# Keep-warm matmuls on the tensor engine in the last batch's second-layer steps

A Trainium2 kernel in raw Bass, reviewed for correctness before it was run.

## The reference

~~~python
import numpy as np
import jax
import jax.numpy as jnp
def _softmax(x, axis=-1):
    return jax.nn.softmax(x, axis=axis)
def _gelu(x):
    return jax.nn.gelu(x, approximate=True)
def _silu(x):
    return jax.nn.silu(x)
def _sigmoid(x):
    return jax.nn.sigmoid(x)
def _layernorm(x, axis=-1, eps=1e-05):
    m = jnp.mean(x, axis=axis, keepdims=True)
    v = jnp.var(x, axis=axis, keepdims=True)
    return (x - m) / jnp.sqrt(v + eps)
def _scatter_add(tgt, idx, src, axis=0):
    return tgt.at[idx].add(src)
def _segment_sum(src, seg, n):
    return jax.ops.segment_sum(src, seg, n)
kernel_name = 'mk_adaln_d2_jaxref_r8_d86b5f'
def setup_inputs(seed: int=0):
    np.random.seed(seed)
    _w = jnp.asarray
    def _L0_attn_setup():
        import jax, jax.numpy as jnp
        import numpy as np
        HIDDEN = 128
        N_HEAD = 16
        HEAD_DIM = HIDDEN // N_HEAD
        def _rope(q, k):
            S, D = (q.shape[-2], q.shape[-1])
            pos = jnp.arange(S, dtype=jnp.float32)[:, None]
            ids = jnp.arange(D // 2, dtype=jnp.float32)
            theta = jnp.power(jnp.float32(10000.0), 2.0 * ids / D)
            ang = pos / theta
            sin = jnp.repeat(jnp.sin(ang), 2, axis=-1)
            cos = jnp.repeat(jnp.cos(ang), 2, axis=-1)
            def rot(t):
                t2 = jnp.stack([-t[..., 1::2], t[..., 0::2]], axis=-1).reshape(t.shape)
                return t * cos + t2 * sin
            return (rot(q), rot(k))
        key = jax.random.key(seed)
        k1, k2, k3 = jax.random.split(key, 3)
        B, S = (4, 256)
        x = jax.random.normal(k1, (B, S, HIDDEN), dtype=jnp.float32)
        w_qkv = jax.random.normal(k2, (3 * HIDDEN, HIDDEN), dtype=jnp.float32) * HIDDEN ** (-0.5)
        w_out = jax.random.normal(k3, (HIDDEN, HIDDEN), dtype=jnp.float32) * HIDDEN ** (-0.5)
        return {'x': x, 'w_qkv': w_qkv, 'w_out': w_out}
    _L0_attn_in = _L0_attn_setup()
    def _L0_ffn_setup():
        import jax, jax.numpy as jnp
        import numpy as np
        NUM_EXPERTS = 8
        TOP_K = 2
        key = jax.random.key(seed)
        ks = jax.random.split(key, 5)
        B, L, E, H, N = (2, 256, 128, 256, NUM_EXPERTS)
        return {'x': jax.random.normal(ks[0], (B, L, E), dtype=jnp.float32), 'gate_kernel': jax.random.normal(ks[1], (E, N), dtype=jnp.float32) / np.sqrt(E), 'w0_kernel': jax.random.normal(ks[2], (N, E, H), dtype=jnp.float32) / np.sqrt(E), 'w1_kernel': jax.random.normal(ks[3], (N, E, H), dtype=jnp.float32) / np.sqrt(E), 'wo_kernel': jax.random.normal(ks[4], (N, H, E), dtype=jnp.float32) / np.sqrt(H)}
    _L0_ffn_in = _L0_ffn_setup()
    _L0_c = _w((lambda *s: np.random.randn(*s).astype(np.float32) * 0.05)(8, 128))
    _L0_wmod = _w((lambda *s: np.random.randn(*s).astype(np.float32) * 0.05)(128, 6 * 128) * 128 ** (-0.5))
    def _L1_attn_setup():
        import jax, jax.numpy as jnp
        import numpy as np
        DIM = 128
        HIDDEN = 256
        QK_DIM = 256
        LN_EPS = 1e-05
        key = jax.random.key(seed)
        ks = jax.random.split(key, 10)
        B, N = (4, 512)
        s = 0.02
        return {'x': jax.random.normal(ks[0], (B, N, DIM), dtype=jnp.float32), 'ln_g': jnp.ones((DIM,), jnp.float32), 'ln_b': jnp.zeros((DIM,), jnp.float32), 'W_hidden': jax.random.normal(ks[1], (DIM, HIDDEN * 2), jnp.float32) * s, 'b_hidden': jnp.zeros((HIDDEN * 2,), jnp.float32), 'W_qk': jax.random.normal(ks[2], (DIM, QK_DIM), jnp.float32) * s, 'b_qk': jnp.zeros((QK_DIM,), jnp.float32), 'os_gamma': jax.random.normal(ks[3], (2, QK_DIM), jnp.float32) * s, 'os_beta': jnp.zeros((2, QK_DIM), jnp.float32), 'W_out': jax.random.normal(ks[4], (HIDDEN, DIM), jnp.float32) * s, 'b_out': jnp.zeros((DIM,), jnp.float32)}
    _L1_attn_in = _L1_attn_setup()
    def _L1_ffn_setup():
        import jax, jax.numpy as jnp
        import numpy as np
        NUM_EXPERTS = 8
        D_MODEL = 128
        D_FF = 512
        BATCH, SEQ = (2, 512)
        key = jax.random.key(seed)
        k_x, k_w1, k_w2 = jax.random.split(key, 3)
        x = jax.random.normal(k_x, (BATCH, SEQ, D_MODEL), dtype=jnp.float32)
        w1 = jax.random.normal(k_w1, (NUM_EXPERTS, D_MODEL, D_FF), dtype=jnp.float32) * (1.0 / np.sqrt(D_MODEL))
        b1 = jnp.zeros((NUM_EXPERTS, D_FF), dtype=jnp.float32)
        w2 = jax.random.normal(k_w2, (NUM_EXPERTS, D_FF, D_MODEL), dtype=jnp.float32) * (1.0 / np.sqrt(D_FF))
        b2 = jnp.zeros((NUM_EXPERTS, D_MODEL), dtype=jnp.float32)
        return {'x': x, 'w1': w1, 'b1': b1, 'w2': w2, 'b2': b2}
    _L1_ffn_in = _L1_ffn_setup()
    _L1_c = _w((lambda *s: np.random.randn(*s).astype(np.float32) * 0.05)(8, 128))
    _L1_wmod = _w((lambda *s: np.random.randn(*s).astype(np.float32) * 0.05)(128, 6 * 128) * 128 ** (-0.5))
    _d = {'L0_attn_x': _L0_attn_in['x'], 'L0_attn_w_qkv': _L0_attn_in['w_qkv'], 'L0_attn_w_out': _L0_attn_in['w_out'], 'L0_ffn_gate_kernel': _L0_ffn_in['gate_kernel'], 'L0_ffn_w0_kernel': _L0_ffn_in['w0_kernel'], 'L0_ffn_w1_kernel': _L0_ffn_in['w1_kernel'], 'L0_ffn_wo_kernel': _L0_ffn_in['wo_kernel'], 'L0_c': _L0_c, 'L0_wmod': _L0_wmod, 'L1_attn_ln_g': _L1_attn_in['ln_g'], 'L1_attn_ln_b': _L1_attn_in['ln_b'], 'L1_attn_W_hidden': _L1_attn_in['W_hidden'], 'L1_attn_b_hidden': _L1_attn_in['b_hidden'], 'L1_attn_W_qk': _L1_attn_in['W_qk'], 'L1_attn_b_qk': _L1_attn_in['b_qk'], 'L1_attn_os_gamma': _L1_attn_in['os_gamma'], 'L1_attn_os_beta': _L1_attn_in['os_beta'], 'L1_attn_W_out': _L1_attn_in['W_out'], 'L1_attn_b_out': _L1_attn_in['b_out'], 'L1_ffn_w1': _L1_ffn_in['w1'], 'L1_ffn_b1': _L1_ffn_in['b1'], 'L1_ffn_w2': _L1_ffn_in['w2'], 'L1_ffn_b2': _L1_ffn_in['b2'], 'L1_c': _L1_c, 'L1_wmod': _L1_wmod}
    _x0 = _d['L0_attn_x']
    _d['L0_attn_x'] = jax.random.normal(jax.random.fold_in(jax.random.key(seed), 1), (8, 512, 128), dtype=_x0.dtype)
    del _x0
    return _d
def reference(L0_attn_x, L0_attn_w_qkv, L0_attn_w_out, L0_ffn_gate_kernel, L0_ffn_w0_kernel, L0_ffn_w1_kernel, L0_ffn_wo_kernel, L0_c, L0_wmod, L1_attn_ln_g, L1_attn_ln_b, L1_attn_W_hidden, L1_attn_b_hidden, L1_attn_W_qk, L1_attn_b_qk, L1_attn_os_gamma, L1_attn_os_beta, L1_attn_W_out, L1_attn_b_out, L1_ffn_w1, L1_ffn_b1, L1_ffn_w2, L1_ffn_b2, L1_c, L1_wmod):
    def _L0_attn_ref(x, w_qkv, w_out):
        import jax, jax.numpy as jnp
        import numpy as np
        HIDDEN = 128
        N_HEAD = 16
        HEAD_DIM = HIDDEN // N_HEAD
        def _rope(q, k):
            S, D = (q.shape[-2], q.shape[-1])
            pos = jnp.arange(S, dtype=jnp.float32)[:, None]
            ids = jnp.arange(D // 2, dtype=jnp.float32)
            theta = jnp.power(jnp.float32(10000.0), 2.0 * ids / D)
            ang = pos / theta
            sin = jnp.repeat(jnp.sin(ang), 2, axis=-1)
            cos = jnp.repeat(jnp.cos(ang), 2, axis=-1)
            def rot(t):
                t2 = jnp.stack([-t[..., 1::2], t[..., 0::2]], axis=-1).reshape(t.shape)
                return t * cos + t2 * sin
            return (rot(q), rot(k))
        B, S, _ = x.shape
        qkv = jnp.einsum('bsd,ed->bse', x, w_qkv)
        qkv = qkv.reshape(B, S, N_HEAD, 3 * HEAD_DIM).transpose(0, 2, 1, 3)
        q, k, v = jnp.split(qkv, 3, axis=-1)
        q, k = _rope(q, k)
        scores = jnp.einsum('bhqd,bhkd->bhqk', q, k)
        probs = jax.nn.softmax(scores, axis=-1)
        out = jnp.einsum('bhqk,bhkd->bhqd', probs, v)
        out = out.transpose(0, 2, 1, 3).reshape(B, S, HIDDEN)
        return jnp.einsum('bsd,ed->bse', out, w_out)
    def _L0_ffn_ref(x, gate_kernel, w0_kernel, w1_kernel, wo_kernel):
        import jax, jax.numpy as jnp
        import numpy as np
        NUM_EXPERTS = 8
        TOP_K = 2
        B, L, E = x.shape
        gate_logits = jnp.einsum('ble,en->bln', x, gate_kernel)
        top_k_weights, top_k_indices = jax.lax.top_k(gate_logits, TOP_K)
        softmax_probs = jax.nn.softmax(top_k_weights.astype(jnp.float32), axis=-1)
        weights = jnp.zeros_like(gate_logits)
        b_idx = jnp.arange(B)[:, None, None]
        l_idx = jnp.arange(L)[:, None]
        weights = weights.at[b_idx, l_idx, top_k_indices].set(softmax_probs)
        layer_w0 = jnp.einsum('ble,neh->blnh', x, w0_kernel)
        layer_w1 = jnp.einsum('ble,neh->blnh', x, w1_kernel)
        layer_mult = jax.nn.silu(layer_w0) * layer_w1
        intermediate = jnp.einsum('blnh,nhe->blne', layer_mult, wo_kernel)
        output = jnp.einsum('blne,bln->ble', intermediate, weights)
        return output
    def _L1_attn_ref(x, ln_g, ln_b, W_hidden, b_hidden, W_qk, b_qk, os_gamma, os_beta, W_out, b_out):
        import jax, jax.numpy as jnp
        import numpy as np
        DIM = 128
        HIDDEN = 256
        QK_DIM = 256
        LN_EPS = 1e-05
        seq_len = x.shape[-2]
        mu = jnp.mean(x, axis=-1, keepdims=True)
        var = jnp.mean(jnp.square(x - mu), axis=-1, keepdims=True)
        normed = (x - mu) * jax.lax.rsqrt(var + LN_EPS) * ln_g + ln_b
        h = jax.nn.silu(normed @ W_hidden + b_hidden)
        v, gate = (h[..., :HIDDEN], h[..., HIDDEN:])
        qk = jax.nn.silu(normed @ W_qk + b_qk)
        q = qk * os_gamma[0] + os_beta[0]
        k = qk * os_gamma[1] + os_beta[1]
        sim = jnp.einsum('bid,biD->bdD', q, k) / seq_len
        attn = jax.nn.softmax(sim, axis=-1)
        out = v * jnp.sum(attn, axis=-1)[:, None, :]
        out = out * gate
        out = out @ W_out + b_out
        return out + x
    def _L1_ffn_ref(x, w1, b1, w2, b2):
        import jax, jax.numpy as jnp
        import numpy as np
        NUM_EXPERTS = 8
        D_MODEL = 128
        D_FF = 512
        BATCH, SEQ = (2, 512)
        B, S, D = x.shape
        E = w1.shape[0]
        T = B * S // E
        tokens = x.reshape(E, T, D)
        h = jnp.einsum('etd,edf->etf', tokens, w1) + b1[:, None, :]
        h = jax.nn.gelu(h)
        y = jnp.einsum('etf,efd->etd', h, w2) + b2[:, None, :]
        return y.reshape(B, S, D)
    x = L0_attn_x
    mod = (_silu(L0_c) @ L0_wmod).reshape(L0_c.shape[0], 6, 1, -1)
    sa, ca, ga, sb, cb, gb = (mod[:, 0], mod[:, 1], mod[:, 2], mod[:, 3], mod[:, 4], mod[:, 5])
    ga = (2 * (ga >= 0) - 1) * jnp.maximum(jnp.abs(ga), 0.25)
    gb = (2 * (gb >= 0) - 1) * jnp.maximum(jnp.abs(gb), 0.25)
    h = _layernorm(x, axis=-1) * (1 + ca) + sa
    x = x + ga * _L0_attn_ref(h, L0_attn_w_qkv, L0_attn_w_out)
    h = _layernorm(x, axis=-1) * (1 + cb) + sb
    x = x + gb * _L0_ffn_ref(h, L0_ffn_gate_kernel, L0_ffn_w0_kernel, L0_ffn_w1_kernel, L0_ffn_wo_kernel)
    mod = (_silu(L1_c) @ L1_wmod).reshape(L1_c.shape[0], 6, 1, -1)
    sa, ca, ga, sb, cb, gb = (mod[:, 0], mod[:, 1], mod[:, 2], mod[:, 3], mod[:, 4], mod[:, 5])
    ga = (2 * (ga >= 0) - 1) * jnp.maximum(jnp.abs(ga), 0.25)
    gb = (2 * (gb >= 0) - 1) * jnp.maximum(jnp.abs(gb), 0.25)
    h = _layernorm(x, axis=-1) * (1 + ca) + sa
    x = x + ga * _L1_attn_ref(h, L1_attn_ln_g, L1_attn_ln_b, L1_attn_W_hidden, L1_attn_b_hidden, L1_attn_W_qk, L1_attn_b_qk, L1_attn_os_gamma, L1_attn_os_beta, L1_attn_W_out, L1_attn_b_out)
    h = _layernorm(x, axis=-1) * (1 + cb) + sb
    x = x + gb * _L1_ffn_ref(h, L1_ffn_w1, L1_ffn_b1, L1_ffn_w2, L1_ffn_b2)
    return x
_drawn_inputs = setup_inputs
def setup_inputs(seed=0):
    import zlib
    import numpy as np
    out = dict(_drawn_inputs(seed))
    spreads = {'L1_attn_ln_g': (1.0, 0.6),
     'L1_attn_ln_b': (0.0, 0.8),
     'L1_attn_b_hidden': (0.0, 0.8),
     'L1_attn_b_qk': (0.0, 0.8),
     'L1_attn_os_beta': (0.0, 0.8),
     'L1_attn_b_out': (0.0, 0.344),
     'L1_ffn_b1': (0.0, 0.488),
     'L1_ffn_b2': (0.0, 0.329)}
    factors = {'L1_attn_W_hidden': 8.0,
     'L1_attn_W_qk': 8.0,
     'L1_attn_os_gamma': 8.0,
     'L1_attn_W_out': 8.0}
    for name, (base, spread) in spreads.items():
        noise = np.random.default_rng([zlib.crc32(name.encode()), seed]).standard_normal(out[name].shape)
        drawn = base * np.exp(spread * noise) if base else spread * noise
        out[name] = jnp.asarray(drawn.astype(out[name].dtype))
    for name, factor in factors.items():
        out[name] = (out[name] * factor).astype(out[name].dtype)
    return out
~~~

## The kernel before

This version passed the check below.

Parts that the change does not touch are left out, as marked.

~~~python
import functools
import numpy as np
import concourse.bass as bass
from concourse import mybir
from contextlib import ExitStack
NB, S, D = 8, 512, 128
LAST = NB - 1
P = 128
NT = S // P
HEADS, HD = 16, 8
GH = 4
GROUPS = HEADS // GH
PARTS = 3
PAIRS = HEADS // 2
GP = GH // 2
PRODUCTS = ((0, 0), (1, 0), (2, 0), (0, 1), (1, 1), (0, 2))
STACK = HD * len(PRODUCTS)
HALF = 64
NEX, HID = 8, 256
HALVES = HID // P
UNITS = NEX * HALVES
QK = 256
HCH = 4
FCH = 4
EPS = 1e-5
HID_ORDER = (0, 2, 1, 3)
GELU_C, GELU_A = 0.7978845608028654, 0.044715
INSTANCES = {
# ... lines 29 to 59 left out
SLOTS = {
# ... lines 61 to 246 left out
    ("C", "xn3"): dict(act=(288, 392, 498, 606, 688, 757, 815, 847)),
    ("C", "xT3"): dict(pe=(454, 609, 782, 959, 1084, 1173, 1244, 1274)),
    ("C", "nT3"): dict(act=(295, 394, 502, 612, 690, 760, 816, 848)),
    ("C", "up"): dict(pe=(457, 464, 477, 483, 613, 626, 633, 640, 786, 796, 801, 810, 962, 967, 972, 985, 1086, 1092,
# ... lines 251 to 290 left out
}
M1_USES = {
    ("P", "xT"): ("p_hi", lambda: 1), ("P", "proj"): ("p_rot", lambda n: n + 1), ("P", "v"): ("p_vn", lambda: 1),
    ("C", "xT"): ("c_hi", lambda: 1), ("C", "qk"): ("c_qz", lambda p: p + 1),
    ("C", "hid"): ("c_hz", lambda c: HID_ORDER.index(c) + 1), ("C", "sim"): ("c_ea", lambda: 2),
    ("C", "out"): ("c_x3", lambda: 1), ("C", "xT3"): ("c_nT3", lambda: 1), ("C", "up"): ("c_u2", lambda c: c + 1),
    ("C", "dn"): ("c_out", lambda h: h + 1),
}
PER_BATCH = {
# ... lines 300 to 302 left out
    "p_stored0": 16 * PARTS, "p_stored1": 16 * PARTS, "p_stack": 64,
    "a_in": 16, "a_xin": 16, "a_wog": 1, "a_vc": 1, "a_smf": 32, "a_max": 32, "a_mp": 4 * GROUPS, "a_mT": GROUPS,
    "a_mrow": GROUPS,
    "a_row": 32 * GROUPS, "a_sef": 32, "a_exp": 32, "a_pv": 16, "a_pvs": GROUPS, "a_pvT": GROUPS,
    "a_rc": GROUPS, "a_o": GROUPS, "a_oT": 1, "a_ot": 1, "a_y": 1, "a_x1": 1,
    "b_in": 32, "b_mv": 1, "b_eps": 2, "b_rstd": 1, "b_xn": 1, "b_xT": 1, "b_hT": 1, "b_hi": 1, "b_lo": 1,
    "b_gate": 1, "b_lg": 1, "b_top": 1, "b_dif": 1, "b_e2": 1, "b_route": 7, "b_w0": UNITS, "b_w1": UNITS,
# ... lines 310 to 316 left out
    "c_nms": 1, "c_ea": 2, "c_r": 1, "c_rs": 1, "c_wo": 1, "c_o": 1, "c_x3": 1,
    "c_mv3": 1, "c_eps3": 2, "c_rstd3": 1, "c_xn3": 1, "c_xT3": 1, "c_nT3": 1, "c_up": 4, "c_u2": 4,
    "c_bs": 1, "c_ub": 4, "c_ut": 4, "c_gl": 4,
    "c_w2g": 1, "c_b2g": 1, "c_keep3": 1, "c_dn": 2, "c_out": 2, "c_stored": 16,
}
def adaln_two_layers(nc, a, out):
    dt = mybir.dt
    f32, f32r, bf16, u32 = dt.float32, dt.float32r, dt.bfloat16, dt.uint32
    ALU = mybir.AluOpType
    ACT = mybir.ActivationFunctionType
    AX = mybir.AxisListType.X
    ctx = ExitStack()
    with ctx:
        def sb(name, shape, dtype=f32):
            return ctx.enter_context(nc.sbuf_tensor(name, shape, dtype))
        def bank(name, n=1):
            return ctx.enter_context(nc.psum_tensor(name, [P, 512 * n], f32))
        sig = {name: ctx.enter_context(nc.semaphore(name)) for name in PER_BATCH}
# ... lines 335 to 341 left out
        mod_d = nc.dram_tensor("mod_d", [2, NB, 6 * D], f32).ap()
        parts_d = nc.dram_tensor("parts_d", [2, STACK, 2, PAIRS * S], bf16).ap()
        cosT, sinT = sb("cosT", [P, S]), sb("sinT", [P, S])
        ident, identb = sb("ident", [P, P]), sb("identb", [P, P], bf16)
        nhalf = sb("nhalf", [P, NT])
        iota8 = sb("iota8", [P, NEX])
# ... lines 348 to 368 left out
        vtok = sb("vtok", [P, NT, D])
        qs, ks = sb("qs", [P, 2, PAIRS, S], bf16), sb("ks", [P, 2, PAIRS, S], bf16)
        vaug = sb("vaug", [P, NT, HEADS, 32])
        probs = sb("probs", [P, 2, GP, 2, S])
# ... lines 373 to 392 left out
        xcn, hc = sb("xcn", [P, NT, D]), sb("hc", [P, NT, D])
        xdn, x3 = sb("xdn", [P, NT, D]), sb("x3", [P, NT, D])
        nt, nt3 = (z[:, :, :].rearrange("p t d -> p (t d)") for z in (xcn, xdn))
        n_hi, n_lo = sb("n_hi", [P, S], f32r), sb("n_lo", [P, S], f32r)
        qz, qt = sb("qz", [P, 2, QK]), sb("qt", [P, 2, QK])
# ... lines 398 to 402 left out
        wos = sb("wos", [P, 2, D])
        tc, tc3, yout = xcn, xdn, x3
        uz, u2 = sb("uz", [P, S]), sb("u2", [P, S])
        hth, hz = u2, uz
# ... lines 407 to 412 left out
        se = bank("scores", 2)
        pv = bank("weighted_values")
        wp = bank("expert_units")
        m0, m1 = bank("shared_ab"), bank("shared_pc")
        s_c = ctx.enter_context(nc.semaphore("constants_loaded"))
        s_c2 = ctx.enter_context(nc.semaphore("late_constants_loaded"))
        s_sx = ctx.enter_context(nc.semaphore("setup_pe"))
        s_sv = ctx.enter_context(nc.semaphore("setup_vector"))
        s_sa = ctx.enter_context(nc.semaphore("setup_scalar"))
        s_md = ctx.enter_context(nc.semaphore("mod_stored"))
        s_ones = ctx.enter_context(nc.semaphore("ones_rows_loaded"))
        s_first = ctx.enter_context(nc.semaphore("first_group_loaded"))
        s_rest = ctx.enter_context(nc.semaphore("first_stack_loaded"))
        s_m1 = ctx.enter_context(nc.semaphore("second_mod_rows"))
        s_e0h = ctx.enter_context(nc.semaphore("gate_weights_high"))
        s_e1h = ctx.enter_context(nc.semaphore("up_weights_high"))
        s_whh = ctx.enter_context(nc.semaphore("hidden_weights_high"))
        s_e0 = ctx.enter_context(nc.semaphore("gate_weights_low"))
        s_e1 = ctx.enter_context(nc.semaphore("up_weights_low"))
        s_wh = ctx.enter_context(nc.semaphore("hidden_weights_low"))
        s_small = ctx.enter_context(nc.semaphore("scaled_constants"))
# ... lines 434 to 459 left out
        def bank_waits(uses, b, stage, step, *args):
            order = [u for u in order_of("pe") if u[:2] in uses]
            at = order.index((stage, step, args, b))
            return [(uses[s, n][0], pb, uses[s, n][1](*g)) for s, n, g, pb in order[:at][-1:]]
        def bank_free(eng, uses, b, stage, step, *args):
            for wait in bank_waits(uses, b, stage, step, *args):
                after(eng, *wait)
        def stack_loaded(eng, b, groups=range(GROUPS)):
            if b == 0:
                if 0 in groups:
                    eng.wait_ge(s_first, 64)
                if 1 in groups:
                    eng.wait_ge(s_rest, 64 * (GROUPS - 1))
            elif b > 0:
                after(eng, "p_stack", b - 1, 64)
        def mm3(out_ap, w_hi, w_lo, x_hi, x_lo):
            nc.tensor.matmul(out_ap, w_lo, x_hi, start=True, stop=False)
            nc.tensor.matmul(out_ap, w_hi, x_lo, start=False, stop=False)
            return nc.tensor.matmul(out_ap, w_hi, x_hi, start=False, stop=True)
        def as_f32(ap):
            return ap.bitcast(f32)
        def w0p(b, u):
            return se[:, 512 * (u % 2):512 * (u % 2 + 1)] if b == LAST else wp[:, :]
        def w1p(b, u):
            return sm[:, 512 * (u % 2):512 * (u % 2 + 1)] if b == LAST else wp[:, :]
        def over_t(row):
            return row.unsqueeze(1).to_broadcast([P, NT, D])
# ... lines 487 to 517 left out
        def last_only(step, eng, E):
            return lambda b, *args: step(eng, E, b, *args) if b == LAST else None
        def not_last(step, eng, E):
            return lambda b, *args: step(eng, E, b, *args) if b != LAST else None
        @block.sync
        def _(sp):
# ... lines 524 to 527 left out
            for L in range(2):
                with nc.allow_non_contiguous_dma("column forms of small vectors"):
                    const(rawc[L], a[f"L{L}_c"].rearrange("b d -> d b"), allow_slow_non_contiguous=True)
                const(wmod[L], a[f"L{L}_wmod"])
            const(ident[:, :], a["ident"])
# ... lines 533 to 542 left out
            def late_loads():
# ... lines 544 to 548 left out
                const2(raw_h, a["L1_attn_W_hidden"])
                const2(bh[:, :], a["L1_attn_b_hidden"].rearrange("(c p) -> p c", p=P), allow_slow_non_contiguous=True)
                for n in range(2):
                    const2(gam[:, n, :], a["L1_attn_os_gamma"][n:n + 1, :].to_broadcast([P, QK]))
# ... lines 553 to 564 left out
                for m in range(2):
                    for n in range(PARTS):
                        at = HALF * m + STACK + n
                        sp.dma_start(ks[at:at + 1, :, :, :].rearrange("o c p s -> o (c p) s"), parts[0:2 * PAIRS, n, :])\
                            .then_inc(s_ones, 16)
# ... lines 570 to 582 left out
            def p_load(b):
# ... lines 584 to 588 left out
                after_all(sp, ("p_hT", b - 1, 1))
                sp.dma_start(pmod[:, :], mod_cols(0, b, 0), allow_slow_non_contiguous=True)\
                    .then_inc(sig["p_inm"], 16)
            def p_store(b, which):
# ... lines 593 to 602 left out
            def p_stack(b):
                after_all(sp, ("p_stored0", b, 16 * PARTS), ("p_stored1", b, 16 * PARTS), ("a_sef", b - 2, 32))
                if b == 0:
                    for g in range(GROUPS):
                        at = slice(GP * g, GP * (g + 1))
                        for n, dst in enumerate((qs, ks)):
                            for m in range(2):
                                sp.dma_start(dst[HALF * m:HALF * m + STACK, 0, at, :].rearrange("x p s -> x (p s)"),
                                             parts_d[n, :, m, GP * g * S:GP * (g + 1) * S]).then_inc(s_rest if g else s_first, 16)
                    return
                for n, dst in enumerate((qs, ks)):
                    for m in range(2):
                        sp.dma_start(dst[HALF * m:HALF * m + STACK, b % 2, :, :].rearrange("x p s -> x (p s)"),
                                     parts_d[n, :, m, :]).then_inc(sig["p_stack"], 16)
            def a_load(b):
# ... lines 618 to 621 left out
            def mrow_out(b, g):
                after_all(sp, ("a_mrow", b, g + 1))
                for m in range(2):
                    at = HALF * m + STACK
                    sp.dma_start(qs[at:at + PARTS, b % 2, GP * g:GP * (g + 1), :]
                                 .rearrange("n p (t s) -> n (p t) s", s=P),
                                 mrow[8 * PARTS * m:8 * PARTS * (m + 1), :]).then_inc(sig["a_row"], 16)
            def b_load(b):
                after_all(sp, ("b_hT", b - 1, 1))
                if b == 0:
                    sp.wait_ge(s_md, 16)
                    sp.wait_ge(s_sx, SX_END)
                sp.dma_start(bmod[:, :], mod_cols(0, b, 3), allow_slow_non_contiguous=True)\
                    .then_inc(sig["b_in"], 16)
                after_all(sp, ("b_x2", b - 1, 1))
# ... lines 637 to 644 left out
            def c_loadu(b):
                after_all(sp, ("c_u2", b - 1, FCH))
                if b == 0:
                    sp.wait_ge(s_md, 32)
                sp.dma_start(cmod[:, :], mod_cols(1, b, 3), allow_slow_non_contiguous=True)\
                    .then_inc(sig["c_inu"], 16)
                sp.dma_start(b1[:, :], a["L1_ffn_b1"][b].rearrange("(c p) -> p c", p=P),
                             allow_slow_non_contiguous=True).then_inc(sig["c_inu"], 16)
                sp.dma_start(w1[:, :], a["L1_ffn_w1"][b]).then_inc(sig["c_inu"], 16)
            def c_loadd(b):
                after_all(sp, ("c_w2g", b - 1, 1), ("c_keep3", b - 1, 1), ("c_dn", b - 1, 2))
                if b == 0:
                    sp.wait_ge(s_md, 32)
                sp.dma_start(cgb[:, :], mod_row(1, b, 5)).then_inc(sig["c_ind"], 16)
                sp.dma_start(b2[:, :], a["L1_ffn_b2"][b].rearrange("(o d) -> o d", o=1).to_broadcast([P, D]))\
                    .then_inc(sig["c_ind"], 16)
                sp.dma_start(w2[:, :, :], a["L1_ffn_w2"][b].rearrange("(c p) d -> p c d", p=P))\
                    .then_inc(sig["c_ind"], 16)
            def c_outp(b):
                after_all(sp, ("c_out", b, 2))
                sp.dma_start(out_d[b], yout[:, :, :]).then_inc(sig["c_stored"], 16)
            walk("sp", {("P", "load"): p_load, ("P", "modst"): mod_store1, ("P", "store"): p_store, ("P", "stack"): p_stack,
                      ("A", "load"): a_load, ("A", "mrow"): mrow_out,
                      ("B", "load"): b_load, ("C", "load"): c_load, ("C", "loadu"): c_loadu, ("C", "loadd"): c_loadd,
                      ("C", "outp"): c_outp}, {})
            sp.wait_ge(sig["c_stored"], 16 * NB)
        @block.tensor
        def _(pe):
            pe.wait_ge(s_c, 16 * N_CONST)
            for n in range(4):
                last = nc.tensor.transpose(m0[:, n * P:(n + 1) * P], raw_qkv[:, n, :], ident[:, :])
            last.then_inc(s_sx, 1)
            pe.wait_ge(s_sv, SV_SILU)
            for L in range(2):
                for half in range(2):
                    dst = (wp[0:NB, 0:3 * D], sm[0:NB, 0:3 * D], se[0:NB, 0:3 * D],
                           se[0:NB, 512:512 + 3 * D])[2 * L + half]
                    last = nc.tensor.matmul(dst, silc[L], wmod[L][:, half * 3 * D:(half + 1) * 3 * D],
                                            start=True, stop=True)
            last.then_inc(s_sx, 1)
            def transposes(bank_ap, src, name, wait, uses, *step, last_readers=()):
                def run(b, *g):
                    after(pe, wait[0], b, wait[1] + (g[0] if g else 0))
                    after_all(pe, *[(held, b - 1, k) for held, k in last_readers])
                    bank_free(pe, uses, b, *step, *g)
                    for t in range(NT):
                        last = nc.tensor.transpose(bank_ap[:, t * P:(t + 1) * P], src[:, t, :], ident[:, :])
                    last.then_inc(sig[name], 1)
                return run
            p_xT = transposes(m1, xpn, "p_xT", ("p_xn", 1), M1_USES, "P", "xT",
                              last_readers=(("p_proj", 2),))
            b_xT = transposes(m0, xbn, "b_xT", ("b_xn", 1), M0_USES, "B", "xT")
            c_xT = transposes(m1, xcn, "c_xT", ("c_xn2", 1), M1_USES, "C", "xT")
            c_xT3 = transposes(m1, xdn, "c_xT3", ("c_xn3", 1), M1_USES, "C", "xT3")
            oT_t = transposes(m0, otok, "a_oT", ("a_o", GROUPS), M0_USES, "B", "oT")
            pvs4 = pvs[:, :].rearrange("p (t q) -> p t q", t=NT)
            def proj(b, n):
                if b == 0 and n == 0:
                    pe.wait_ge(s_sv, SV_SPLIT)
                after(pe, "p_lo", b, 1)
                bank_free(pe, M1_USES, b, "P", "proj", n)
                mm3(m1[:, :], wp_hi[:, n, :], wp_lo[:, n, :], hp_hi[:, :], hp_lo[:, :]).then_inc(sig["p_proj"], 1)
            def v(b):
                if b == 0:
                    pe.wait_ge(s_sv, SV_SPLIT)
                after(pe, "p_hT", b, 1)
                bank_free(pe, M1_USES, b, "P", "v")
                for t in range(NT):
                    at = slice(t * P, (t + 1) * P)
                    last = nc.tensor.matmul(m1[:, at], hp[:, at], wv[:, :], start=True, stop=True)
                last.then_inc(sig["p_v"], 1)
            def smax(b, g, n):
                p, t = GP * g + n // NT, n % NT
                if n == 0 and (b == 0 or g == 0):
                    stack_loaded(pe, b, [g])
                after(pe, "a_max", b, 8 * g + n)
                for m in range(2):
                    at = slice(HALF * m, HALF * m + STACK)
                    last = nc.tensor.matmul(sm[:, 512 * m:512 * (m + 1)], qs[at, b % 2, p, t * P:(t + 1) * P],
                                            ks[at, b % 2, p, :], start=True, stop=True)
                last.then_inc(sig["a_smf"], 1)
            def mT(b, g):
                after(pe, "a_mp", b, 4 * (g + 1))
                if b == 0 and g == 0:
                    pe.wait_ge(s_sv, SV_SPLIT)
                bank_free(pe, M0_USES, b, "A", "mT", g)
                nc.tensor.transpose(m0[0:PARTS * 16, 0:P // 2].bitcast(bf16),
                                    mpart[:, :, :, :].rearrange("p m n c -> p (m n c)"),
                                    identb[:, :]).then_inc(sig["a_mT"], 1)
            def sexp(b, g, kt, j):
                n = 8 * g + 2 * kt + j
                if b == 0 and n == 0:
                    pe.wait_ge(s_m1, SM_COPIED)
                    pe.wait_ge(s_ones, 32 * PARTS)
                if n % 8 == 0:
                    after(pe, "a_row", b, 32 * (g + 1))
                after(pe, "a_exp", b, n)
                p = GP * g + j
                for m in range(2):
                    at = slice(HALF * m, HALF * m + STACK + PARTS)
                    last = nc.tensor.matmul(se[:, 512 * m:512 * (m + 1)], ks[at, b % 2, p, kt * P:(kt + 1) * P],
                                            qs[at, b % 2, p, :], start=True, stop=True)
                last.then_inc(sig["a_sef"], 1)
            def pvm(b, g, kt):
                if kt == 0:
                    after(pe, "a_pvs", b, g)
                    after(pe, "a_vc", b, 1)
                after(pe, "a_exp", b, 8 * g + 2 * kt + 2)
                for j in range(GH):
                    last = nc.tensor.matmul(pv[32 * j:32 * j + 32, :], vaug[:, kt, PAIRS * (j // 2) + GP * g + j % 2, :],
                                            probs[:, kt % 2, j % 2, j // 2, :], start=(kt == 0), stop=(kt == NT - 1))
                last.then_inc(sig["a_pv"], 1)
            def pvT(b, g):
                after(pe, "a_pvs", b, g + 1)
                bank_free(pe, M0_USES, b, "A", "pvT", g)
                for t in range(NT):
                    last = nc.tensor.transpose(m0[:, t * P:(t + 1) * P], pvs4[:, t, :], ident[:, :])
                last.then_inc(sig["a_pvT"], 1)
            def y(b):
                after(pe, "a_ot", b, 1)
                after(pe, "a_wog", b, 1)
                bank_free(pe, M0_USES, b, "B", "y")
                for t in range(NT):
                    at = slice(t * P, (t + 1) * P)
                    last = nc.tensor.matmul(m0[:, at], oT[:, at], wog[:, :], start=True, stop=True)
                last.then_inc(sig["a_y"], 1)
            def gate(b):
                after(pe, "b_hT", b, 1)
                if b == 0:
                    pe.wait_ge(s_c2, 16 * N_LATE)
                bank_free(pe, M0_USES, b, "B", "gate")
                for t in range(NT):
                    last = nc.tensor.matmul(m0[:, t * NEX:(t + 1) * NEX], hb[:, t * P:(t + 1) * P], gate_w[:, :],
                                            start=True, stop=True)
                last.then_inc(sig["b_gate"], 1)
            def w0(b, u):
                if u == 0:
                    after(pe, "b_lo", b, 1)
                    if b == 0:
                        pe.wait_ge(s_e0, 1)
                    if b == LAST:
                        after(pe, "a_exp", b, 32)
                at = slice(u * P, (u + 1) * P)
                if b == LAST:
                    after(pe, "b_u", b, max(u - 1, 0))
                else:
                    after(pe, "b_mu", b, u)
                mm3(w0p(b, u), e0_hi[:, at], e0_lo[:, at], hb_hi[:, :], hb_lo[:, :]).then_inc(sig["b_w0"], 1)
            def w1_(b, u):
                if u == 0:
                    after(pe, "b_lo", b, 1)
                    if b == 0:
                        pe.wait_ge(s_e1, 1)
                    if b == LAST:
                        after(pe, "a_max", b, 32)
                at = slice(u * P, (u + 1) * P)
                if b == LAST:
                    after(pe, "b_mu", b, max(u - 1, 0))
                else:
                    after(pe, "b_u", b, u + 1)
                mm3(w1p(b, u), e1_hi[:, at], e1_lo[:, at], hb_hi[:, :], hb_lo[:, :]).then_inc(sig["b_w1"], 1)
            def down(b, e, h):
                after(pe, "b_mu", b, 2 * e + 2)
                bank_free(pe, M0_USES, b, "B", "down", e, h)
                for t in range(2 * h, 2 * h + 2):
                    at = slice(t * P, (t + 1) * P)
                    for f in range(HALVES):
                        last = nc.tensor.matmul(m0[:, at], mu[:, (2 * e + f) % 4, at], eo[:, e, f, :],
                                                start=(f == 0), stop=(f == HALVES - 1))
                last.then_inc(sig["b_down"], 1)
            def qk(b, p):
                after(pe, "c_nT", b, 1)
                if b == 0 and p == 0:
                    pe.wait_ge(s_c2, 16 * N_LATE)
                bank_free(pe, M1_USES, b, "C", "qk", p)
                for n in range(2):
                    at = slice((2 * p + n) * P, (2 * p + n + 1) * P)
                    last = nc.tensor.matmul(m1[:, n * QK:(n + 1) * QK], nt[:, at], wqk[:, :], start=True, stop=True)
                last.then_inc(sig["c_qk"], 1)
            def hid(b, c):
                after(pe, "c_lo", b, 1)
                if b == 0 and c == HID_ORDER[0]:
                    pe.wait_ge(s_wh, 1)
                bank_free(pe, M1_USES, b, "C", "hid", c)
                at = slice(c * P, (c + 1) * P)
                mm3(m1[:, :], wh_hi[:, at], wh_lo[:, at], n_hi[:, :], n_lo[:, :]).then_inc(sig["c_hp"], 1)
            def sim(b):
                after(pe, "c_kq", b, 2)
                after(pe, "c_kk", b, 2)
                bank_free(pe, M1_USES, b, "C", "sim")
                for n in range(2):
                    for t in range(NT):
                        last = nc.tensor.matmul(m1[:, n * QK:(n + 1) * QK], kq[:, 0, t, n * P:(n + 1) * P],
                                                kq[:, 1, t, :], start=(t == 0), stop=(t == NT - 1))
                last.then_inc(sig["c_sim"], 1)
            def c_out(b):
                after(pe, "c_vg", b, 2)
                after(pe, "c_wo", b, 1)
                bank_free(pe, M1_USES, b, "C", "out")
                for t in range(NT):
                    at = slice(t * P, (t + 1) * P)
                    for n in range(2):
                        last = nc.tensor.matmul(m1[:, at], vg[:, n, at], wos[:, n, :], start=(n == 0), stop=(n == 1))
                last.then_inc(sig["c_o"], 1)
            def up(b, c):
                if c == 0:
                    after(pe, "c_nT3", b, 1)
                    after(pe, "c_inu", b, 48)
                bank_free(pe, M1_USES, b, "C", "up", c)
                at = slice(c * P, (c + 1) * P)
                nc.tensor.matmul(m1[:, :], w1[:, at], nt3, start=True, stop=True).then_inc(sig["c_up"], 1)
            def dn(b, h):
                after(pe, "c_gl", b, FCH)
                after(pe, "c_w2g", b, 1)
                bank_free(pe, M1_USES, b, "C", "dn", h)
                for t in range(2 * h, 2 * h + 2):
                    at = slice(t * P, (t + 1) * P)
                    for c in range(FCH):
                        last = nc.tensor.matmul(m1[:, at], gl[:, c, at], w2[:, c, :], start=(c == 0),
                                                stop=(c == FCH - 1))
                last.then_inc(sig["c_dn"], 1)
            walk("pe", {("P", "xT"): p_xT, ("P", "proj"): proj, ("P", "v"): v,
                      ("A", "max"): smax, ("A", "mT"): mT, ("A", "exp"): sexp, ("A", "pv"): pvm,
                      ("A", "pvT"): pvT, ("B", "oT"): oT_t, ("B", "y"): y, ("B", "xT"): b_xT,
                      ("B", "gate"): gate, ("B", "w0"): w0, ("B", "w1"): w1_, ("B", "down"): down, ("C", "xT"): c_xT,
                      ("C", "qk"): qk, ("C", "hid"): hid, ("C", "sim"): sim, ("C", "out"): c_out,
                      ("C", "xT3"): c_xT3, ("C", "up"): up, ("C", "dn"): dn}, {})
        @block.scalar
        def _(act):
            act.wait_ge(s_c, 16 * N_CONST)
            for L in range(2):
                nc.scalar.activation(tanc[L], rawc[L], ACT.Tanh, scale=0.5).then_inc(s_sa, 1)
            def e0_high(b):
                if b == 0:
                    act.wait_ge(s_c2, 16 * N_LATE)
                    nc.scalar.activation(e0_hi[:, :], raw0, ACT.Copy).then_inc(s_e0h, 1)
            def e1_high(b):
                if b == 0:
                    act.wait_ge(s_c2, 16 * N_LATE)
                    nc.scalar.activation(e1_hi[:, :], raw1, ACT.Copy).then_inc(s_e1h, 1)
            def wh_high(b):
                if b == 0:
                    act.wait_ge(s_c2, 16 * N_LATE)
                    nc.scalar.activation(wh_hi[:, :], raw_h, ACT.Copy).then_inc(s_whh, 1)
            def small(b):
                if b == 0:
                    act.wait_ge(s_c2, 16 * N_LATE)
                    nc.scalar.activation(bhh[:, :], bh[:, :], ACT.Copy, scale=0.5).then_inc(s_small, 1)
                    for n in range(2):
                        nc.scalar.activation(gam[:, n, :], gam[:, n, :], ACT.Copy, scale=0.5).then_inc(s_small, 1)
                    nc.scalar.activation(wout[:, :, :], wout[:, :, :], ACT.Copy, scale=0.25).then_inc(s_small, 1)
# ... lines 896 to 940 left out
            def pvcopy(b, g):
                after(act, "a_pv", b, NT * (g + 1))
                after(act, "a_pvT", b, g)
                if g == 0:
                    after(act, "a_y", b - 1, 1)
                nc.scalar.activation(pvs[:, :], pv[:, :], ACT.Copy).then_inc(sig["a_pvs"], 1)
            def vcopy_out(b):
                after(act, "p_v", b, 1)
                after(act, "a_vc", b - 1, 1)
                nc.scalar.activation(vtok[:, :, :].rearrange("p t d -> p (t d)"), m1[:, :], ACT.Copy)\
                    .then_inc(sig["p_vn"], 1)
            def part0(b, n):
# ... lines 953 to 976 left out
            def hid(b, c):
                n = HID_ORDER.index(c)
                after(act, "c_hp", b, n + 1)
                after(act, "c_hs", b, n)
                if n == 0:
                    after(act, "c_gl", b - 1, FCH)
                    if b == 0:
                        act.wait_ge(s_small, 1)
                nc.scalar.activation(hth[:, :], m1[:, :], ACT.Tanh, scale=0.5, bias=bhh[:, c:c + 1])
                nc.scalar.activation(hz[:, :], m1[:, :], ACT.Identity, bias=bh[:, c:c + 1]).then_inc(sig["c_hz"], 1)
            def simexp(b):
                after(act, "c_nms", b, 1)
                after(act, "c_hs", b, HCH)
                for n in range(2):
                    nc.scalar.activation(ea[:, n, :], m1[:, n * QK:(n + 1) * QK], ACT.Exp, scale=1.0 / S,
                                         bias=cst[:, 1, n:n + 1], accum_out=cst[:, 2, n:n + 1])\
                        .then_inc(sig["c_ea"], 1)
            def up(b, c):
                after(act, "c_up", b, c + 1)
                after(act, "c_gl", b, c)
                if c == 0:
                    after(act, "c_wo", b, 1)
                    after(act, "c_u2", b - 1, FCH)
                    nc.scalar.activation(b1s[:, :], b1[:, :], ACT.Copy, scale=GELU_A ** 0.5).then_inc(sig["c_bs"], 1)
                nc.scalar.activation(uz[:, :], m1[:, :], ACT.Identity, bias=b1[:, c:c + 1])
                after(act, "c_bs", b, 1)
                nc.scalar.activation(u2[:, :], m1[:, :], ACT.Square, scale=GELU_A ** 0.5, bias=b1s[:, c:c + 1])\
                    .then_inc(sig["c_u2"], 1)
            def down(b, e, h):
# ... lines 1006 to 1020 left out
            walk("act", {
# ... lines 1022 to 1024 left out
                ("C", "xn2"): normalise("c", hc, xcn, "c_nm2", "c_xn2", lambda b: ("c_h", b, 1)),
                ("C", "xn3"): normalise("d", x3, xdn, "c_nm3", "c_xn3", lambda b: ("c_out", b - 1, 2)),
                ("P", "hT"): modulate("p_hT", m1[:, :], hp, (pmod[:, 0:1], pmod[:, 1:2]), "p_xT",
                                      lambda b: ("p_inm", b, 16), (hp_hi, "p_hi", lambda b: [("p_proj", b - 1, 2)])),
                ("P", "split"): part0, ("P", "split2"): part1, ("P", "v"): vcopy_out,
# ... lines 1030 to 1035 left out
                ("B", "route"): route, ("B", "w0"): w0, ("B", "down"): down,
                ("C", "nT"): modulate("c_nT", m1[:, :], nt, (ln_gb[:, 1:2], ln_gb[:, 0:1]), "c_xT",
                                      lambda b: ("c_xT", b, 1), (n_hi, "c_hi", lambda b: [("c_hp", b - 1, HCH)])),
                ("C", "nT3"): modulate("c_nT3", m1[:, :], nt3, (cmod[:, 0:1], cmod[:, 1:2]), "c_xT3",
                                       lambda b: ("c_inu", b, 48)),
                ("C", "qkz"): qkt, ("C", "hid"): hid, ("C", "simexp"): simexp, ("C", "up"): up, ("C", "upg"): upg}, {})
        @block.vector
        def _(dve):
            V = nc.vector
# ... lines 1045 to 1058 left out
            dve.wait_ge(s_c, 16 * N_CONST)
            link(V.tensor_copy(identb[:, :], ident[:, :]))
            dve.wait_ge(s_sa, 2)
            for L in range(2):
# ... lines 1063 to 1119 left out
            def rot(b, n):
                after(dve, "p_proj", b, n + 1)
                after(dve, "p_sum", b, n)
                V.tensor_tensor(rot1[:, :], m1[:, :], cosT[:, :], ALU.mult)
                V.tensor_tensor(rot2[0:HALF, :], m1[HALF:P, :], sinT[HALF:P, :], ALU.mult)
                V.tensor_tensor(rot2[HALF:P, :], m1[0:HALF, :], sinT[0:HALF, :], ALU.mult).then_inc(sig["p_rot"], 1)
            def smax(b, g, n):
                after(dve, "a_smf", b, 8 * g + n + 1)
                if n == 0:
                    after(dve, "a_mp", b, max(4 * (g - 1), 0))
                V.tensor_reduce(negmax[:, g % 2, :, n], sm[:, :].rearrange("p (m s) -> p m s", m=2), AX, ALU.max,
                                negate=True)\
                    .then_inc(sig["a_max"], 1)
            def onorm(b, g):
# ... lines 1134 to 1207 left out
            def qkz(b, p):
# ... lines 1209 to 1215 left out
                else:
                    after(dve, "c_vg", b - 1, 2)
                V.tensor_tensor(qz[:, :, :], m1[:, :].rearrange("p (n c) -> p n c", n=2),
                                bqk[:, :].unsqueeze(1).to_broadcast([P, 2, QK]), ALU.add).then_inc(sig["c_qz"], 1)
            def qks(b, p):
# ... lines 1221 to 1223 left out
            def hids(b, c):
                n = HID_ORDER.index(c)
                after(dve, "c_hz", b, n + 1)
                after(dve, "c_vg", b, n // 2)
# ... lines 1228 to 1235 left out
            def simmax(b):
                after(dve, "c_sim", b, 1)
                V.tensor_reduce(cst[:, 0, :], m1[:, :].rearrange("p (n c) -> p n c", n=2), AX, ALU.max, negate=True)\
                    .then_inc(sig["c_nm"], 1)
                after(dve, "c_nm", b, 1)
# ... lines 1241 to 1258 left out
            def res(b):
                after(dve, "c_o", b, 1)
                after(dve, "c_keep", b, 1)
                after(dve, "c_stored", b - 1, 16)
                V.tensor_tensor(x3[:, :, :], bank_t(m1), hc[:, :, :], ALU.add).then_inc(sig["c_x3"], 1)
            def upa(b, c):
                after(dve, "c_u2", b, c + 1)
# ... lines 1266 to 1271 left out
            def fin(b, h):
                after(dve, "c_dn", b, h + 1)
                after(dve, "c_keep3", b, 1)
                t = slice(2 * h, 2 * h + 2)
                V.scalar_tensor_tensor(out=yout[:, t, :], in0=bank_t(m1)[:, t, :], scalar=0.5, in1=x3[:, t, :],
                                       op0=ALU.mult, op1=ALU.add).then_inc(sig["c_out"], 1)
            walk("dve", {
# ... lines 1279 to 1293 left out
        def _(pool):
            G = nc.gpsimd
# ... lines 1296 to 1384 left out
N_CONST, N_LATE = 14, 17
SV_ONES = 3
SV_SILU = 8
SV_MOD = 24
SV_SPLIT = 31
SM_COPIED = 2
SM_MOD = 16
SX_END = 2
PER_BATCH.update({n + "s": 1 for n in ("p_mv", "b_mv", "c_mv", "c_mv2", "c_mv3", "b_top")})
_INS = ['L0_attn_x', 'L0_attn_w_qkv', 'L0_attn_w_out', 'L0_ffn_gate_kernel', 'L0_ffn_w0_kernel', 'L0_ffn_w1_kernel',
# ... lines 1395 to 1397 left out
def shape_constants():
# ... lines 1399 to 1403 left out
    return {"cosT": cosT, "sinT": sinT, "ident": np.eye(P, dtype=np.float32),
            "nhalf": np.full((P, NT), -0.5, np.float32),
            "iota8": np.tile(np.arange(NEX, dtype=np.float32), (P, 1))}
def kernel(**inputs):
# ... lines 1408 to 1412 left out
    for name, value in {**given, **shape_constants()}.items():
        arrays[f"in_{name}"] = value
        args[name] = nc.dram_tensor(f"in_{name}", value.shape, mybir.dt.from_np(value.dtype), kind="ExternalInput").ap()
    out = nc.dram_tensor("out", (NB, S, D), mybir.dt.float32, kind="ExternalOutput").ap()
# ... lines 1417 to 1420 left out
~~~

## The change

In the last batch no other batch remains to overlap with, so the tensor engine waits on the scalar and vector engines between the second layer's steps and its clock can drop. The change issues short runs of throwaway bf16 matmuls before each of `qk`, `hid`, `sim`, `c_out`, `c_xT3` and `up`, so that the array stays busy and the real matmuls run at full rate. They write the attention bank `pv`, which is free once the last group's weighted values have been copied out. They read `identb` and the idle half of `qs`, so no new memory is needed.

~~~diff
--- before.py
+++ after.py
@@ -694,9 +694,9 @@
             p_xT = transposes(m1, xpn, "p_xT", ("p_xn", 1), M1_USES, "P", "xT",
                               last_readers=(("p_proj", 2),))
             b_xT = transposes(m0, xbn, "b_xT", ("b_xn", 1), M0_USES, "B", "xT")
             c_xT = transposes(m1, xcn, "c_xT", ("c_xn2", 1), M1_USES, "C", "xT")
-            c_xT3 = transposes(m1, xdn, "c_xT3", ("c_xn3", 1), M1_USES, "C", "xT3")
+            c_xT3_only = transposes(m1, xdn, "c_xT3", ("c_xn3", 1), M1_USES, "C", "xT3")
             oT_t = transposes(m0, otok, "a_oT", ("a_o", GROUPS), M0_USES, "B", "oT")
             pvs4 = pvs[:, :].rearrange("p (t q) -> p t q", t=NT)
             def proj(b, n):
                 if b == 0 and n == 0:
@@ -722,8 +722,13 @@
                     at = slice(HALF * m, HALF * m + STACK)
                     last = nc.tensor.matmul(sm[:, 512 * m:512 * (m + 1)], qs[at, b % 2, p, t * P:(t + 1) * P],
                                             ks[at, b % 2, p, :], start=True, stop=True)
                 last.then_inc(sig["a_smf"], 1)
+            def filler(b, n):
+                if b == LAST:
+                    after(pe, "a_pvs", b, GROUPS)
+                    for _ in range(n):
+                        nc.tensor.matmul(pv[:, :], identb[0:STACK, :], qs[0:STACK, 0, 0, :], start=True, stop=True)
             def mT(b, g):
                 after(pe, "a_mp", b, 4 * (g + 1))
                 if b == 0 and g == 0:
                     pe.wait_ge(s_sv, SV_SPLIT)
@@ -812,8 +817,9 @@
                         last = nc.tensor.matmul(m0[:, at], mu[:, (2 * e + f) % 4, at], eo[:, e, f, :],
                                                 start=(f == 0), stop=(f == HALVES - 1))
                 last.then_inc(sig["b_down"], 1)
             def qk(b, p):
+                filler(b, (6, 4)[p])
                 after(pe, "c_nT", b, 1)
                 if b == 0 and p == 0:
                     pe.wait_ge(s_c2, 16 * N_LATE)
                 bank_free(pe, M1_USES, b, "C", "qk", p)
@@ -821,15 +827,17 @@
                     at = slice((2 * p + n) * P, (2 * p + n + 1) * P)
                     last = nc.tensor.matmul(m1[:, n * QK:(n + 1) * QK], nt[:, at], wqk[:, :], start=True, stop=True)
                 last.then_inc(sig["c_qk"], 1)
             def hid(b, c):
+                filler(b, (18, 7, 14, 7)[HID_ORDER.index(c)])
                 after(pe, "c_lo", b, 1)
                 if b == 0 and c == HID_ORDER[0]:
                     pe.wait_ge(s_wh, 1)
                 bank_free(pe, M1_USES, b, "C", "hid", c)
                 at = slice(c * P, (c + 1) * P)
                 mm3(m1[:, :], wh_hi[:, at], wh_lo[:, at], n_hi[:, :], n_lo[:, :]).then_inc(sig["c_hp"], 1)
             def sim(b):
+                filler(b, 7)
                 after(pe, "c_kq", b, 2)
                 after(pe, "c_kk", b, 2)
                 bank_free(pe, M1_USES, b, "C", "sim")
                 for n in range(2):
@@ -837,17 +845,22 @@
                         last = nc.tensor.matmul(m1[:, n * QK:(n + 1) * QK], kq[:, 0, t, n * P:(n + 1) * P],
                                                 kq[:, 1, t, :], start=(t == 0), stop=(t == NT - 1))
                 last.then_inc(sig["c_sim"], 1)
             def c_out(b):
+                filler(b, 18)
                 after(pe, "c_vg", b, 2)
                 after(pe, "c_wo", b, 1)
                 bank_free(pe, M1_USES, b, "C", "out")
                 for t in range(NT):
                     at = slice(t * P, (t + 1) * P)
                     for n in range(2):
                         last = nc.tensor.matmul(m1[:, at], vg[:, n, at], wos[:, n, :], start=(n == 0), stop=(n == 1))
                 last.then_inc(sig["c_o"], 1)
+            def c_xT3(b):
+                filler(b, 22)
+                c_xT3_only(b)
             def up(b, c):
+                filler(b, (3, 7, 7, 7)[c])
                 if c == 0:
                     after(pe, "c_nT3", b, 1)
                     after(pe, "c_inu", b, 48)
                 bank_free(pe, M1_USES, b, "C", "up", c)
~~~

## The check

The check is the build for the chip, then a run in the instruction-level simulator with its race detector on. The run must end, and the outputs must be finite and agree with the reference within bounds. The ways it can end:

A. it passes
B. a data race: two accesses to the same memory (SBUF, PSUM or DRAM) that nothing orders, a PSUM bank conflict among them
C. a semaphore race: a wait that different increments can meet, or an increment or clear that is not ordered with a wait and can change what the wait sees
D. deadlock or hang: instructions wait on each other for ever, whether the build finds the cycle, the simulator stops, or the run times out
E. NaN or inf turns up in an output or on the way
F. wrong values: finite, but they differ from the reference by more than the check allows
G. a read of memory that was never written or still holds another tile's data, or an access out of bounds
H. the build refuses the kernel: no space, an operand or instruction that the hardware rules do not allow, or a check of the builder such as low-precision accumulation
I. the chip stops the program with an error

## The review, before the run

**PSUM bank `pv`.** In the code shown, `pvm` (PE) is its only writer and `pvcopy` (ACT) its only reader. `filler` first waits `after(pe, "a_pvs", b, GROUPS)`, which is 7·4 + 4 = 32. That count is reached only when the copy of batch 7, group 3 has completed, so no ACT read overlaps the new writes. No later group exists, and in the last batch `w0p` and `w1p` use `se` and `sm`, not `pv`. The visible C steps all use `m1`. Nothing visible reads the filler result, so its values cannot reach an output.

**Fillers against each other and against `pvm`.** All are PE writes. The Trainium skill's PSUM page says matmuls start and complete in program order, so their writes land in issue order. The kernel already relies on this in `mm3`, where three unsynchronised matmuls hit the same bytes. Each filler is a closed group with `start=True, stop=True`, and `pvm` closed its four quadrants at `kt == NT - 1`. Clearing the written-bits of `pv` therefore disturbs no open sum. `m1` is another bank.

**Operand `qs[0:STACK, 0, 0, :]`.** The batch parity of 7 is 1, so half 0 holds batch 6's stack. Its writers are `p_stack(6)`, on rows 0–47 and 64–111, and `mrow_out(6, g)`, on rows 48–50 and 112–114. Only rows 0–47 are read. PE waited for `p_stack` at 6·64 in `smax(6, 0, 0)` and at 7·64 in `smax(7, 0, 0)`. `p_stack(7)` and `mrow_out(7, ·)` write half 1, and there is no batch 8. `smax` already read the same region, so it is initialised and finite.

**Operand `identb`.** DVE writes it once in setup. PE passed `s_sv >= SV_SPLIT` before the first `mT`, which reads the whole tensor.

**Deadlock.** `pvT(7, 3)` already waits for `a_pvs` at the same 32. It precedes `oT`, `y`, the B steps and `c_xT` of batch 7 through data dependences. PE is in order and the previous version finished, so every filler's wait is already met when PE reaches it. The fillers stand before the real steps' waits and hold back no increment another engine needs in order to satisfy `a_pvs`.

**Semaphore counts.** Fillers carry no `then_inc`, so every `PER_BATCH` total is unchanged. The added wait is on a semaphore incremented only by ACT. `bank_waits` looks up steps by name, and the walk order is unchanged.

**Wrapping of `xT3`.** `c_xT3_only` keeps the sequence `"C", "xT3"`, its signal and its bank wait. The new `c_xT3(b)` calls it once, and the walk takes that name with no extra arguments.

**Indices.** `(6, 4)[p]` covers p = 0, 1, since two token tiles are done per step and NT is 4. `(18, 7, 14, 7)[HID_ORDER.index(c)]` and `(3, 7, 7, 7)[c]` each cover four chunks. The total is 127 extra matmuls.

**Operand rules.** lhsT is [48, 128] bf16, rhs is [48, 512] bf16, and the output is [128, 512] fp32, exactly one 2 KiB bank. K = 48 from partition 0 with N = 512 is what `smax` issues already. Both operands start at partition 0.

**End of kernel.** The real `dn` matmuls follow the last filler on PE, and the final `c_stored` wait follows those. No filler is outstanding at the end.

**Numerics.** No real operand, bank or ordering changes.

**Least trust.** Repeated full overwrites of `pv` by one engine with no semaphore between them are new here. Earlier same-bank sequences were accumulations, disjoint columns or partitions, or separated by a reader. A detector that excused only accumulation would object, but in-order PE writes make that unlikely. A smaller doubt is that an allocation in the omitted lines might alias half 0 of `qs`; the two-batch rotation makes that unattractive.

Chances: A 91%, B 4%, C 0.5%, D 1%, E 0.5%, F 1%, G 1%, H 0.5%, I 0.5%.

Forecast: A

## The result

The version passed the check.

## An earlier try

An earlier version of this change read memory that it had not written, or went out of bounds:

~~~text
RuntimeError: Attempt to read data for sbuf tensor qs (id: 42) accessed memory that's partially uninitialized
~~~

From that version to this one:

~~~diff
--- before.py
+++ after.py
@@ -721,19 +721,19 @@
                 for m in range(2):
                     at = slice(HALF * m, HALF * m + STACK)
                     last = nc.tensor.matmul(sm[:, 512 * m:512 * (m + 1)], qs[at, b % 2, p, t * P:(t + 1) * P],
                                             ks[at, b % 2, p, :], start=True, stop=True)
                 last.then_inc(sig["a_smf"], 1)
             def filler(b, n):
                 if b == LAST:
                     after(pe, "a_pvs", b, GROUPS)
                     for _ in range(n):
-                        nc.tensor.matmul(pv[:, :], identb[:, :], qs[:, 0, 0, :], start=True, stop=True)
+                        nc.tensor.matmul(pv[:, :], identb[0:STACK, :], qs[0:STACK, 0, 0, :], start=True, stop=True)
             def mT(b, g):
                 after(pe, "a_mp", b, 4 * (g + 1))
                 if b == 0 and g == 0:
                     pe.wait_ge(s_sv, SV_SPLIT)
                 bank_free(pe, M0_USES, b, "A", "mT", g)
                 nc.tensor.transpose(m0[0:PARTS * 16, 0:P // 2].bitcast(bf16),
                                     mpart[:, :, :, :].rearrange("p m n c -> p (m n c)"),
                                     identb[:, :]).then_inc(sig["a_mT"], 1)
             def sexp(b, g, kt, j):
~~~

## Which parts matter

Each of these was run through the same check:

- the change without its part at lines 816 to 816 (from `after(pe, "c_nT", b, 1)`) of the kernel before: passed the check

## Why

The riskiest place is the operand `qs`, and the earlier try decides it. That version used `identb[:, :]` with `qs[:, 0, 0, :]`, all 128 partitions, and the simulator stopped with `Attempt to read data for sbuf tensor qs (id: 42) accessed memory that's partially uninitialized`. Two groups of writers of `qs` are shown.

- `p_stack` fills `HALF * m:HALF * m + STACK`, which is rows 0–47 and 64–111.
- `mrow_out` fills `at:at + PARTS` with `at = HALF * m + STACK`, which is rows 48–50 and 112–114.

In the lines shown nothing writes rows 51–63 or 115–127. The message names the tensor, not the rows, so those rows are an inference from these slices. The real steps shown do not read them: `smax` takes `HALF * m + STACK` as its end and `sexp` takes `HALF * m + STACK + PARTS`.

The present version reads `qs[0:STACK, 0, 0, :]` and cuts `identb` to the same 48 rows, so the contraction lengths agree. Batch 6 used half 0 (`b % 2`). `smax` of batch 6 read those rows and columns as `qs[at, b % 2, p, t * P:(t + 1) * P]`, with p = 0 and t = 0..3, after its own `stack_loaded` wait. Batch 7's loads go to half 1. The discarded product did not excuse the wider read, because the simulator checks the bytes that enter the array.

The bank `pv` comes next. Its writers in the lines shown are `pvm` and now `filler`, both on PE. Its only reader shown is `pvcopy` on ACT. `after(pe, "a_pvs", b, GROUPS)` asks for 7·4 + 4 = 32, which the last `pvcopy` of batch 7 reaches. `pvT` of group 3 already waits for the same count. The chain `a_o`, `a_ot`, `a_y` and on to the second layer appears to follow from it, partly through lines left out. The wait in `filler` therefore looks redundant, and a version without it was not run.

The guard `if b == LAST:` carries more weight. In an earlier batch, a later batch's `pvm` may have an accumulation open in `pv` while the second layer runs. On a chip, a filler with `start=True` would then overwrite the partial sum, and the next accumulating `pvm` matmul would add to the filler's result, giving wrong values. It could also meet that batch's `pvcopy`, which the filler's wait does not cover. Not run; how the batches interleave is in lines left out.

The 127 writes to one bank by one engine, in runs of up to 22 with no semaphore inside a run, were accepted by the race detector. Each is a closed group with `start=True, stop=True`, and `pvm` closed its own at `kt == NT - 1`. Had the target been `m1`, the fillers, which stand before `bank_free`, could have destroyed results that ACT and DVE had not yet read; not run.

No filler carries `then_inc`, so no total in `PER_BATCH` moves. `c_xT3` keeps its signal and its bank wait through `c_xT3_only`.

The run without the filler in `qk` also passed. That part is not needed for correctness, and the remaining fillers, 117 of them, stand without it. The other parts were not tried singly.

The evidence does not settle whether the fillers save any time.

## On a chip

The pass says nothing about whether the fillers hold the array at full clock; the Trainium skill's page on the TensorE clock gate gives a free-running window of about 3.4 µs, so the gain depends on the gaps measured on a chip. The back-to-back PE writes to `pv` rest on in-order completion, which the review took from the PSUM page; no chip run is shown.

## The review in hindsight

The review forecast a pass and was right. The deciding step was the check on `qs`: "Only rows 0–47 are read", joined with the listed rows of `p_stack` and `mrow_out` and with "`smax` already read the same region, so it is initialised and finite". Those same row lists suggest why the earlier, wider slice failed: rows 51–63 and 115–127 appear in neither.

Its ranking pointed elsewhere than the earlier failure. It put the least trust in repeated writes to `pv` by one engine, while the place that had actually failed in an earlier try was the partition range of the `qs` operand. The review closed that place correctly; its smaller doubt about `qs` concerned aliasing, not the rows, and it did not say that a full-height slice would break.

## What to carry to other kernels

When matmuls are added only for their timing, check their operands as strictly as real ones: the simulator refuses unwritten bytes even where the product is thrown away. List the partition rows each writer fills and compare them with the slice, because a tensor declared with 128 partitions may have gaps that the real steps never read. Then check that the target bank has no open accumulation group and no access by another engine still running or to come, and that the added instructions change no semaphore total.
